# A change to a kernel

A Trainium2 kernel in raw Bass. Each change is traced through the code before it is run; then its result is given, and at the end why.

## The inputs

From the reference program:

~~~python
kernel_name = 'mk_adaln_d2_jaxref_r8_b4b77e'
~~~

The reference program's inputs, by name, type and shape:

~~~text
L0_attn_x: float32 [4, 1024, 128]
L0_attn_qkv_w: float32 [128, 384]
L0_attn_qkv_b: float32 [384]
L0_attn_out_w: float32 [128, 128]
L0_attn_out_b: float32 [128]
L0_attn_norm1_w: float32 [128]
L0_attn_norm2_w: float32 [128]
L0_attn_mlp_w1: float32 [128, 512]
L0_attn_mlp_b1: float32 [512]
L0_attn_mlp_w2: float32 [512, 128]
L0_attn_mlp_b2: float32 [128]
L0_ffn_router_w: float32 [8, 128]
L0_ffn_router_bias: float32 [8]
L0_ffn_sw1: float32 [128, 256]
L0_ffn_sw3: float32 [128, 256]
L0_ffn_sw2: float32 [256, 128]
L0_ffn_ew1: float32 [8, 128, 128]
L0_ffn_ew2: float32 [8, 128, 128]
L0_c: float32 [4, 128]
L0_wmod: float32 [128, 768]
L1_attn_Wq: float32 [128, 128]
L1_attn_Wk: float32 [128, 128]
L1_attn_Wv: float32 [128, 128]
L1_attn_Wo: float32 [128, 128]
L1_attn_Wg: float32 [128, 128]
L1_attn_bg: float32 [128]
L1_ffn_Wqkv: float32 [6, 128, 3072]
L1_ffn_q_scale: float32 [6, 64]
L1_ffn_k_scale: float32 [6, 64]
L1_ffn_Wo: float32 [6, 1024, 128]
L1_ffn_ln_g: float32 [6, 128]
L1_ffn_ln_b: float32 [6, 128]
L1_ffn_W1: float32 [6, 128, 682]
L1_ffn_b1: float32 [6, 682]
L1_ffn_W2: float32 [6, 341, 128]
L1_ffn_b2: float32 [6, 128]
L1_c: float32 [4, 128]
L1_wmod: float32 [128, 768]
~~~

## The kernel

This version passes the check below. Parts that the changes do not touch are left out, as marked.

~~~python
from contextlib import ExitStack
import concourse.bass as bass
from concourse import mybir
F32 = mybir.dt.float32
BF16 = mybir.dt.bfloat16
ALU = mybir.AluOpType
ACT = mybir.ActivationFunctionType
AX = mybir.AxisListType
ds = bass.ds
P = 128
B, L, C = 4, 1024, 128
N = B * L
TPB = L // P
NT = N // P
GW = 512
NG = N // GW
GPB = L // GW
HEADS = 16
HD = C // HEADS
VW = 32
F_MLP = 4 * C // P
EXPERTS = 8
SHARED = 256 // P
DEPTH = 6
DH = 64
INNER = HEADS * DH
PAIRS = HEADS // 2
WIN = 32
NWIN = P // WIN
KEYS = 2 * WIN
HALO = WIN
DIN = int(C * 4 * 2 / 3)
CH = [(0, 128), (128, 128), (256, DIN - 256)]
# ... lines 34 to 39 stand in the diff
    with ctx:
        def sb(name, shape, dt=F32, scope=ctx):
            return scope.enter_context(nc.sbuf_tensor(name, shape, dt))
        primed = []
        def sem(name):
            return ctx.enter_context(nc.semaphore(name))
        def step(name):
            primed.append(sem(name))
            return primed[-1]
        X = sb("X", [P, N])
        H = sb("H", [P, N])
        XSA = sb("XSA", [P, B * XSW])
        XSF = sb("XSF", [P, B * XSW])
        Wqkv = sb("Wqkv", [P, 3 * INNER])
# ... lines 54 to 60 left out
        ident = sb("ident", [P, P])
# ... lines 62 to 139 left out
        rope = sb("rope", [P, 2, TPB, 2 * DH], scope=late)
        ropel = sb("ropel", [P, 2, TPB, 2 * DH], scope=late)
        wmask = sb("wmask", [P, 2, GW], BF16, scope=late)
        identh = sb("identh", [P, P], BF16, scope=late)
# ... lines 144 to 156 stand in the diff
        pE = sb("pE", [P, INNER], scope=work)
        pT = sb("pT", [P, PAIRS, P], scope=work)
# ... lines 159 to 165 stand in the diff
        fx = sb("fx", [P, 2, GW], scope=ffn)
        gl = sb("gl", [P, 3, GW], scope=ffn)
        hg = sb("hg", [P, 3, GW], scope=ffn)
        ffn.close()
        late.close()
        PS = ctx.enter_context(nc.psum_tensor("PS", [P, 8, GW], F32))
        s_load = sem("s_load")
        s_load2 = sem("s_load2")
        s_wa = sem("s_wa")
        s_wf = sem("s_wf")
        s_out = sem("s_out")
# ... lines 177 to 182 stand in the diff
        n_mean, n_xc, n_sq, n_var = step("n_mean"), step("n_xc"), step("n_sq"), step("n_var")
        n_ve, n_ln, n_r, n_used, n_out = step("n_ve"), step("n_ln"), step("n_r"), step("n_used"), step("n_out")
        a_ht, a_qk, a_qf, a_kf = step("a_ht"), step("a_qk"), step("a_qf"), step("a_kf")
        a_abs, a_exp, a_ln, a_qsp = sem("a_abs"), step("a_exp"), step("a_ln"), step("a_qsp")
# ... lines 187 to 192 left out
        d_y, d_h2, d_x = step("d_y"), step("d_h2"), step("d_x")
        e_lg, e_sg, e_sgt, e_s, e_dve = step("e_lg"), step("e_sg"), step("e_sgt"), step("e_s"), step("e_dve")
        e_comb, e_cT, e_cTs = step("e_comb"), step("e_cT"), step("e_cTs")
        e_u, e_act, e_mul, e_down, e_y, e_x = (step("e_u"), step("e_act"), step("e_mul"), step("e_down"),
# ... lines 197 to 208 stand in the diff
        t_s, t_max, t_sub, t_exp = step("t_s"), step("t_max"), step("t_sub"), step("t_exp")
        t_pT, t_pTc, t_o, t_orec, t_on = (step("t_pT"), step("t_pTc"), step("t_o"), step("t_orec"),
                                          step("t_on"))
        t_oT, t_oTc, t_y, t_h, t_xs = step("t_oT"), step("t_oTc"), step("t_y"), step("t_h"), step("t_xs")
        h_u, h_act, h_hg, h_y, h_h, h_xs = (step("h_u"), step("h_act"), step("h_hg"), step("h_y"),
                                            step("h_h"), step("h_xs"))
        loads = [
# ... lines 216 to 222 left out
            (wr[:, :], a["router_wT"]), (rbias[:, :], a["router_bias"].broadcast_to([P, EXPERTS])),
            (sw1[:, :], a["sw1"]), (sw3[:, :], a["sw3"]), (sw2[:, :, :], a["sw2"]),
# ... lines 225 to 232 stand in the diff
            sp.dma_start(Wqkv[:, :], a["Wqkv"][ds(l, 1), :, :].rearrange("o p n -> (o p) n")).then_inc(s_wa, 16)
            sp.dma_start(Wo6[:, :, :], a["Wo"][ds(l, 1), :, :, :].rearrange("o p c n -> (o p) c n")).then_inc(s_wa, 16)
            sp.dma_start(qks[:, :, :], a["qks"][ds(l, 1), :, :].broadcast_to([P, 2, DH])).then_inc(s_wa, 16)
        def load_ffn(sp, l):
            sp.dma_start(W1[:, :], a["W1"][ds(l, 1), :, :].rearrange("o p n -> (o p) n")).then_inc(s_wf, 16)
            sp.dma_start(W2[:, :, :], a["W2"][ds(l, 1), :, :, :].rearrange("o p c n -> (o p) c n")).then_inc(s_wf, 16)
            sp.dma_start(lncol[:, :], a["lncol"][ds(l, 1), :, :].rearrange("o p n -> (o p) n")).then_inc(s_wf, 16)
            sp.dma_start(b1col[:, :], a["b1col"][ds(l, 1), :, :].rearrange("o p n -> (o p) n")).then_inc(s_wf, 16)
            sp.dma_start(b2col[:, :], a["b2col"][ds(l, 1), :, :].rearrange("o p n -> (o p) n")).then_inc(s_wf, 16)
        def wait_apart(eng, semaphore, value):
            eng.wait_ge(semaphore, value)
            eng.sem_inc(s_apart, 1)
        def end_phase(eng, n):
            eng.drain().then_inc(s_phase, 1)
            wait_apart(eng, s_phase, 4 * n + 4)
# ... lines 248 to 251 left out
        LN_MLP, ST_MLP = NG, 2 * NG
        LN_MOE, ST_MOE = NG, 3 * NG
        LN_PREP1, ST_PREP1 = 2 * NG, 4 * NG
        LN_WO1, ST_WO1 = 3 * NG, 5 * NG
        LN_FFN, ST_FFN = 4 * NG, 6 * NG
        def mean_pe(pe, src, u, bank):
            pe.wait_ge(n_xc, u + 1)
            pe.matmul(PS[:, bank, :], onesm[:, :], src, start=True, stop=True).then_inc(n_mean, 1)
        def centre_dve(dve, src, u, su, bank):
            dve.wait_ge(n_mean, u + 2)
            dve.wait_ge(n_used, su + 1)
            dve.tensor_tensor(xc[:, :], src, PS[:, bank, :], ALU.subtract).then_inc(n_xc, 1)
        def square_act(act, src, su):
            act.wait_ge(n_var, su + 1)
            act.activation(sq[:, :], src, ACT.Square).then_inc(n_sq, 1)
        def var_pe(pe, su, bank):
            pe.wait_ge(n_sq, su + 2)
            pe.wait_ge(n_ve, su + 1)
            pe.matmul(PS[:, bank, :], onesm[:, :], sq[:, :], start=True, stop=True).then_inc(n_var, 1)
        def eps_dve(dve, su, bank, eps):
# ... lines 272 to 278 stand in the diff
            act.wait_ge(n_ln, su + 2)
            act.activation(rs[:, :], rs[:, :], ACT.Exp, scale=-0.5).then_inc(n_r, 1)
        def affine_dve(dve, dst, u, su, scale, shift):
            dve.wait_ge(n_r, su + 2)
            dve.wait_ge(n_out, u + 1)
            dve.tensor_tensor(xn[:, :], xc[:, :], rs[:, :], ALU.mult).then_inc(n_used, 1)
            dve.wait_ge(n_used, su + 2)
            dve.tensor_scalar(dst, xn[:, :], scale, shift, ALU.mult, ALU.add).then_inc(n_out, 1)
# ... lines 287 to 293 left out
        def la_pe(pe, i, n, cosine):
# ... lines 295 to 311 left out
            for q in range(4):
                mm = pe.matmul(PS[:, 2 + q, :], kf[:, :], Qbd[:, 4 * q:4 * q + 4, :].rearrange("p h t -> p (h t)"),
                               start=True, stop=True)
            mm.then_inc(a_s, 1)
# ... lines 316 to 324 left out
            for h in range(HEADS):
                r = VW * (h % 4)
                mm = pe.matmul(PS[r:r + VW, 6, (h // 4) * P:(h // 4 + 1) * P], vaug[:, h, :], Pm[:, h, :],
# ... lines 328 to 331 left out
            for c in range(kinds):
                mm = pe.matmul(PS[:, 0, c * w:(c + 1) * w], ktok[:, c, :], vaug[:, :, 0:HD + 1], start=True, stop=True)
# ... lines 334 to 336 left out
            for q in range(4):
                mm = pe.transpose(PS[:, 7, q * P:(q + 1) * P], oT[:, q, :], ident[:, :])
# ... lines 339 to 371 left out
        def la_dve(dve, i, n, cosine):
# ... lines 373 to 401 left out
            dve.tensor_tensor(Pm[:, :, :], PS[:, 2:6, :].rearrange("p b (h t) -> p (b h) t", t=P),
                              cmask[:, 0 if cosine else 1, :].unsqueeze(1).broadcast_to([P, HEADS, P]),
                              ALU.mult).then_inc(a_pm, 1)
            dve.wait_ge(a_st, n + 2)
            new = stnew[:, 0:kinds, :, :].rearrange("p c h v -> p (c h) v")
            dve.tensor_tensor(new, PS[:, 0, 0:kinds * w].rearrange("p (h v) -> p h v", v=HD + 1),
                              hm9[:, 0:kinds * HEADS, :], ALU.mult).then_inc(a_stm, 1)
            dve.wait_ge(a_stm, n + 2)
            sums = state[:, 0:kinds, :, 0:HD + 1].rearrange("p c h v -> p (c h) v")
            dve.tensor_tensor(sums, sums, new, ALU.add).then_inc(a_state, 1)
            dve.wait_ge(a_ot, n + 2)
            o = PS[:, 7, :].rearrange("p (h v) -> p h v", v=VW)
            dve.tensor_scalar(nrm[:, :], o[:, :, HD], 1e-6, None, ALU.add).then_inc(a_nrm, 1)
# ... lines 415 to 417 left out
            dve.tensor_tensor(ctxt[:, :].rearrange("p (h d) -> p h d", d=HD), o[:, :, 0:HD],
                              rec[:, :].unsqueeze(2).broadcast_to([P, HEADS, HD]), ALU.mult).then_inc(a_ctx, 1)
# ... lines 420 to 423 left out
        def mlp_a_pe(pe, g):
            pe.wait_ge(d_h, g + 1)
            pe.matmul(PS[:, 2, :], wo0[:, :], group(XSA, g), start=True, stop=True).then_inc(d_wo, 1)
            var_pe(pe, ST_MLP + g, 1)
        def mlp_b_pe(pe, g):
            pe.wait_ge(n_used, ST_MLP + g + 2)
# ... lines 430 to 434 left out
            for f in range(F_MLP):
                pe.wait_ge(d_act, F_MLP * g + f + 2)
                mm = pe.matmul(PS[:, 7, :], mw2[:, f, :], hidm[:, f, :], start=(f == 0), stop=(f == F_MLP - 1))
            mm.then_inc(d_y, 1)
# ... lines 439 to 445 stand in the diff
                act.wait_ge(d_y, g + 1)
                act.activation(hidm[:, f, :], PS[:, 3 + f, :], ACT.Gelu_apprx_tanh,
                               bias=cols0[:, 4 + f:5 + f]).then_inc(d_act, 1)
        def mlp_a_dve(dve, g):
            su = ST_MLP + g
            dve.wait_ge(d_wo, g + 2)
            dve.scalar_tensor_tensor(group(H, g), PS[:, 2, :], cols0[:, 0:1], group(H, g), ALU.add, ALU.add).then_inc(d_h, 1)
# ... lines 453 to 455 left out
            dve.scalar_tensor_tensor(hin[:, ds(g % 2, 1), :], group(H, g).unsqueeze(1), cols0[:, 2:3],
                                     rs[:, :].unsqueeze(1), ALU.mult, ALU.mult).then_inc(n_used, 1)
        def mlp_b_dve(dve, g):
            dve.wait_ge(d_y, g + 2)
            dve.scalar_tensor_tensor(group(H, g), PS[:, 7, :], cols0[:, 3:4], group(H, g), ALU.add, ALU.add).then_inc(d_h2, 1)
            dve.wait_ge(d_h2, g + 2)
            dve.scalar_tensor_tensor(group(X, g), group(H, g), modcol(0, GATE_A, g), group(X, g),
                                     ALU.mult, ALU.add).then_inc(d_x, 1)
        ITEMS = SHARED + EXPERTS
        def moe_router_pe(pe, g):
            pe.wait_ge(n_out, LN_MOE + g + 2)
            pe.wait_ge(e_cTs, g + 1)
            pe.matmul(PS[0:EXPERTS, 2, :], wr[:, :], hin[:, ds(g % 2, 1), :], start=True, stop=True).then_inc(e_lg, 1)
            wait_apart(pe, e_sg, g + 2)
            for t in range(4):
                mm = pe.transpose(PS[:, 2, t * EXPERTS:(t + 1) * EXPERTS], sgT[:, t * P:(t + 1) * P],
                                  ident[0:EXPERTS, 0:EXPERTS])
            mm.then_inc(e_sgt, 1)
        def moe_weights_pe(pe, g):
            pe.wait_ge(e_comb, g + 2)
            for t in range(4):
                mm = pe.transpose(PS[0:EXPERTS, 2, t * P:(t + 1) * P], comb[:, t, :], ident[:, :])
            mm.then_inc(e_cT, 1)
        def moe_up_pe(pe, g, k):
            c = ITEMS * g + k
            pe.wait_ge(e_mul, c)
            if k < SHARED:
                first, second, rhs2 = sw1[:, k * P:(k + 1) * P], sw3[:, k * P:(k + 1) * P], hin[:, ds(g % 2, 1), :]
            else:
                first, second, rhs2 = ew1[:, k - SHARED, :], esel[:, k - SHARED, :], combT[:, :]
# ... lines 486 to 500 left out
        def moe_mul_dve(dve, g, k):
# ... lines 502 to 504 left out
            dve.tensor_tensor(hid2[:, k % 2, :], hid[:, k % 2, :], PS[:, 5 + k % 2, :], ALU.mult).then_inc(e_mul, 1)
        ROUTE = 12
        def moe_route_dve(dve, g):
# ... lines 508 to 532 left out
            dve.tensor_tensor(gsel[:, :, :], ssel[:, :, :], den[:, 3, :].unsqueeze(2).broadcast_to([P, 4, EXPERTS]), ALU.mult)
            link(dve.tensor_tensor(gelse[:, :, :], selm[:, :, :], den[:, 4, :].unsqueeze(2).broadcast_to([P, 4, EXPERTS]), ALU.mult))
            assert k[0] == ROUTE
# ... lines 536 to 582 stand in the diff
                    mm = pe.matmul(PS[WIN * w:WIN * (w + 1), bank, at * VB_W:(at + 1) * VB_W],
                                   pT[:, p, WIN * w:WIN * (w + 1)], Vbd[:, w, p, :], start=True, stop=True)
# ... lines 585 to 611 stand in the diff
                    mm = pe.matmul(PS[WIN * w:WIN * (w + 1), 6 + p // 4, (p % 4) * P:(p % 4 + 1) * P],
# ... lines 613 to 643 stand in the diff
                for hd in range(2):
                    ins = act.activation(Vbd[64 * hd:64 * hd + KEYS, w, :, hd * DH:(hd + 1) * DH],
                                         v[:, :, hd * DH:(hd + 1) * DH], ACT.Copy)
            return ins
        def vc_act(act, i, n):
            act.wait_ge(t_o, n + 1)
            act.wait_ge(t_va, n + 2)
            v_windows(act, 0, (1, 3)).then_inc(t_vac, 1)
            act.wait_ge(t_vb, n + 2)
            v_windows(act, 2, (0, 2)).then_inc(t_vbc, 1)
# ... lines 654 to 671 stand in the diff
            dve.wait_ge(s_wa, 16 * loads_a * (l + 1))
            dve.tensor_tensor(ropel[:, 0, :, :], rope[:, 0, :, :],
                              qks[:, :, :].rearrange("p k d -> p (k d)").unsqueeze(1).broadcast_to([P, TPB, 2 * DH]), ALU.mult)
# ... lines 675 to 680 left out
            ins.then_inc(t_rope, 1)
            dve.wait_ge(t_rope, l + 2)
        def softmax_dve(dve, i, n):
            dve.wait_ge(t_s, n + 2)
            dve.tensor_reduce(smax[:, :], heads(two_banks(6), KEYS), AX.X, ALU.max).then_inc(t_max, 1)
            dve.wait_ge(t_max, n + 2)
            dve.wait_ge(t_exp, n + 1)
            dve.tensor_tensor(heads(ssub[:, :], KEYS), heads(two_banks(6), KEYS),
# ... lines 689 to 728 stand in the diff
                ins = dve.reciprocal(orec[:, 2 * p0:2 * (p0 + cnt)].rearrange("p (c s) -> p c s", s=2), o[:, :, 2 * DH:VB_W])
            ins.then_inc(t_orec, 1)
            dve.wait_ge(t_orec, n + 2)
            dve.wait_ge(t_oT, n + 1)
            for p0, cnt, o in spans:
                for s in range(2):
                    ins = dve.tensor_tensor(
                        On[:, :].rearrange("p (c d) -> p c d", d=2 * DH)[:, p0:p0 + cnt, s * DH:(s + 1) * DH],
                        o[:, :, s * DH:(s + 1) * DH],
                        orec[:, :].rearrange("p (c s) -> p c s", s=2)[:, p0:p0 + cnt, s:s + 1].broadcast_to([P, cnt, DH]), ALU.mult)
            ins.then_inc(t_on, 1)
        def resid_dve(dve, i, n):
# ... lines 741 to 821 stand in the diff
            pe.wait_ge(n_out, LN_FFN + n + 2)
            for c in range(3):
                c0, m = CH[c]
# ... lines 825 to 830 left out
        def ff_down_pe(pe, g, n):
            for c in range(3):
                c0, m = CH[c]
                pe.wait_ge(h_hg, 3 * n + c + 2)
                mm = pe.matmul(PS[:, 2, :], W2[0:m, c, :], hg[0:m, c, :], start=(c == 0), stop=(c == 2))
            mm.then_inc(h_y, 1)
        def ff_act(act, g, n):
            for c in range(3):
                c0, m = CH[c]
# ... lines 840 to 842 left out
        def ff_mul_dve(dve, g, n):
            for c in range(3):
                c0, m = CH[c]
                dve.wait_ge(h_act, 3 * n + c + 2)
                dve.wait_ge(h_y, n + 1)
                dve.scalar_tensor_tensor(hg[0:m, c, :], PS[0:m, 5 + c, :], b1col[0:m, c:c + 1], gl[0:m, c, :],
                                         ALU.add, ALU.mult).then_inc(h_hg, 1)
        def ff_h_dve(dve, g, n):
            dve.wait_ge(h_y, n + 2)
            dve.scalar_tensor_tensor(group(H, g), PS[:, 2, :], b2col[:, 0:1], group(H, g), ALU.add, ALU.add).then_inc(h_h, 1)
# ... lines 853 to 862 left out
        def ff_pool(pool, g, n):
            off = xs_off(pool, g)
# ... lines 865 to 878 left out
        def ff_first_pe(pe, g, n):
            ff_mean_pe(pe, g, n)
            var_pe(pe, ST_FFN + n, 1)
        def ff_sq_act(act, g, n):
            act.wait_ge(n_xc, LN_FFN + n + 2)
# ... lines 884 to 896 stand in the diff
        def ff_body_dve(dve, g, n, more):
            if more:
# ... lines 899 to 905 left out
        def _(sp):
# ... lines 907 to 913 left out
            for dst, src in late_loads:
                sp.dma_start(dst, src).then_inc(s_load2, 16)
# ... lines 916 to 920 left out
            with sp.Fori(0, NG) as g:
                sp.wait_ge(f_x, g + NG + 2)
                sp.dma_start(out[:, ds(g * GW, GW)], group(X, g)).then_inc(s_out, 16)
            sp.wait_ge(s_out, 16 * NG)
        @block.tensor
        def _(pe):
            pe.wait_ge(s_load, 16 * len(loads))
            pe.wait_ge(s_silu, 1)
            for k in range(2):
                for j in range(6):
                    o = (6 * k + j) * B
                    mm = pe.matmul(PS[:, 0, o:o + B], wmod[:, k, j * C:(j + 1) * C], scT[:, k, :], start=True, stop=True)
# ... lines 933 to 970 left out
            with pe.Fori(0, NG) as g:
# ... lines 972 to 974 left out
                mean_pe(pe, group(X, g), LN_WO1 + g, 0)
                var_pe(pe, ST_WO1 + g, 1)
            end_phase(pe, PH_WO1)
# ... lines 978 to 984 stand in the diff
                groups(pe, l, ff_first_pe, ff_body_pe)
                end_phase(pe, PH_LAYERS + 2 * l + 1)
        @block.scalar
# ... lines 988 to 993 stand in the diff
                square_act(act, xc[:, :], ST_PREP0 + 2 * g)
                rsqrt_act(act, ST_PREP0 + 2 * g)
# ... lines 996 to 1006 left out
            mlp_b_act(act, NG - 1)
            end_phase(act, PH_MLP)
# ... lines 1009 to 1015 stand in the diff
                for k in range(ITEMS):
                    moe_act(act, g, k)
            end_phase(act, PH_MOE)
# ... lines 1019 to 1027 stand in the diff
            end_phase(act, PH_ATT1)
            with act.Fori(0, NG) as g:
                act.wait_ge(n_xc, LN_WO1 + g + 2)
                square_act(act, xc[:, :], ST_WO1 + g)
                rsqrt_act(act, ST_WO1 + g)
# ... lines 1033 to 1038 stand in the diff
                groups(act, l, ff_first_act, ff_body_act)
                end_phase(act, PH_LAYERS + 2 * l + 1)
        @block.gpsimd
        def _(pool):
# ... lines 1043 to 1063 left out
            with pool.Fori(0, NG) as g:
                off = xs_off(pool, g)
# ... lines 1066 to 1082 left out
        def _(dve):
# ... lines 1084 to 1126 left out
            with dve.Fori(0, NG) as g:
# ... lines 1128 to 1136 left out
                dve.scalar_tensor_tensor(group(X, g), PS[:, 7, :], modcol(0, GATE_B, g), group(X, g),
                                         ALU.mult, ALU.add).then_inc(e_x, 1)
# ... lines 1139 to 1150 left out
            with dve.Fori(0, NG) as g:
                u, su = LN_WO1 + g, ST_WO1 + g
                dve.wait_ge(f_wo, g + 2)
                dve.scalar_tensor_tensor(group(X, g), PS[:, 2, :], modcol(1, GATE_A, g), group(X, g),
                                         ALU.mult, ALU.add).then_inc(f_x, 1)
                dve.wait_ge(f_x, g + 2)
                centre_dve(dve, group(X, g), u, su, 0)
                eps_dve(dve, su, 1, 1e-5)
                affine_dve(dve, group(H, g), u, su, modcol(1, SCALE_B, g), modcol(1, SHIFT_B, g))
# ... lines 1160 to 1165 stand in the diff
                end_phase(dve, PH_LAYERS + 2 * l)
                dve.wait_ge(s_wf, 16 * loads_f * (l + 1))
                groups(dve, l, ff_first_dve, ff_body_dve)
                end_phase(dve, PH_LAYERS + 2 * l + 1)
            with dve.Fori(0, NG) as g:
                dve.scalar_tensor_tensor(group(X, g), group(H, g), modcol(1, GATE_B, g), group(X, g),
# ... lines 1172 to 1180 stand in the diff
    k["hm9"] = np.broadcast_to(np.tile(k["hmask"], (1, 2))[:, :, None], (P, 2 * HEADS, HD + 1)).astype(f)
    causal = (rows[None, :] >= rows[:, None])
    diff = (rows[None, :] - rows[:, None]) * (np.pi / 2 / L)
# ... lines 1184 to 1193 left out
    half = np.arange(0, DH, 2)
    freq = np.arange(L)[:, None] / 10000.0 ** (half / DH)[None]
    freq = np.concatenate([freq, freq], 1)
    base = (half + 0.4 * DH) / (1.4 * DH)
# ... lines 1198 to 1211 stand in the diff
    import concourse.bacc as bacc
    from concourse import mybir as mb
    from concourse.bass_utils import run_bass_kernel_spmd as run
# ... lines 1215 to 1247 left out
    w2 = np.zeros((DEPTH, 3, P, C), np.float32)
    b1 = np.zeros((DEPTH, P, 6), np.float32)
    for c, (c0, m) in enumerate(CH):
# ... lines 1251 to 1262 left out
~~~

## The check

Each version is built for the chip and then run in the instruction-level simulator with its race detector on. The run must end, and the outputs must be finite and agree with the reference within bounds. A version can fail by a data race, a semaphore race, a deadlock, NaN or inf, wrong values, a read of memory that it has not written, or a refusal by the build. The simulator fills memory that was never written with NaN and refuses most reads of bytes that still belong to an earlier tile.

## Change 1, to the kernel above

~~~diff
--- before.py
+++ after.py
@@ -34,6 +34,7 @@
 XSW = HALO + L + 4
 QK_SCALE = 8.0
 NEG = -3.0e38
+LOG_EXP = "natural_log_exp_and_others"
 VB_W = 2 * DH + 2
 def build(nc, a, out):
     ctx = ExitStack()
@@ -144,13 +145,15 @@
         kbd = sb("kbd", [P, PAIRS, 2, HALO + P], scope=late)
         Vbd = sb("Vbd", [P, NWIN, PAIRS, VB_W], scope=late)
         work = ExitStack()
-        xt = sb("xt", [P, HALO + P], scope=work)
+        xt = sb("xt", [P, P], scope=work)
+        xv = sb("xv", [P, HALO + P], scope=work)
         sqk = sb("sqk", [P, 2, INNER], scope=work)
         ss = sb("ss", [P, 2, HEADS], scope=work)
         ssm = sb("ssm", [P, 2, HEADS], scope=work)
         rqk = sb("rqk", [P, 2, HEADS], scope=work)
         qkn = sb("qkn", [P, 2, INNER], scope=work)
         m1 = sb("m1", [P, 2, INNER], scope=work)
+        m2 = sb("m2", [P, 2, INNER], scope=work)
         qT = sb("qT", [P, PAIRS, P], scope=work)
         smax = sb("smax", [P, HEADS], scope=work)
         ssub = sb("ssub", [P, INNER], scope=work)
@@ -159,7 +162,6 @@
         orec = sb("orec", [P, HEADS], scope=work)
         On = sb("On", [P, INNER], scope=work)
         OTs = sb("OTs", [P, PAIRS, P], scope=work)
-        m2 = sqk
         rot = m1
         work.close()
         ffn = ExitStack()
@@ -177,6 +179,7 @@
         s_const = sem("s_const")
         s_phase = sem("s_phase")
         s_apart = sem("s_apart")
+        s_cast = sem("s_cast")
         s_silu = sem("s_silu")
         s_modps = sem("s_modps")
         s_mod = sem("s_mod")
@@ -197,12 +200,10 @@
                                                step("e_y"), step("e_x"))
         g_ps, g_out = step("g_ps"), step("g_out")
         f_wo, f_x, f_xs = step("f_wo"), step("f_x"), step("f_xs")
-        t_rope, t_xt, t_q, t_k = step("t_rope"), step("t_xt"), step("t_q"), step("t_k")
-        t_sqq, t_sqk, t_redq, t_redk = step("t_sqq"), step("t_sqk"), step("t_redq"), step("t_redk")
-        t_smq, t_smk, t_rq, t_rk = step("t_smq"), step("t_smk"), step("t_rq"), step("t_rk")
-        t_lnq, t_lnk = step("t_lnq"), step("t_lnk")
-        t_nq, t_nk, t_m, t_rotq, t_rotk = (step("t_nq"), step("t_nk"), step("t_m"), step("t_rotq"),
-                                           step("t_rotk"))
+        t_rope, t_xt, t_xv, t_q, t_k = step("t_rope"), step("t_xt"), step("t_xv"), step("t_q"), step("t_k")
+        t_sqq, t_sqk, t_red, t_sm = step("t_sqq"), step("t_sqk"), step("t_red"), step("t_sm")
+        t_ln, t_root, t_nq, t_nk = step("t_ln"), step("t_root"), step("t_nq"), step("t_nk")
+        t_mq, t_mk, t_rotq, t_rotk = step("t_mq"), step("t_mk"), step("t_rotq"), step("t_rotk")
         t_va, t_vb, t_vac, t_vbc = step("t_va"), step("t_vb"), step("t_vac"), step("t_vbc")
         t_qT, t_kT, t_qTc, t_kTc, t_halo = (step("t_qT"), step("t_kT"), step("t_qTc"), step("t_kTc"),
                                             step("t_halo"))
@@ -225,8 +226,8 @@
             (ew1[:, :, :], a["ew1"]), (ew2[:, :, :], a["ew2"]), (wl1[:, :, :], a["wl1"]),
             (bg1[:, :], a["bg1"]), (esel[:, :, :], a["esel"]), (low[:, :, :], a["low"]),
         ]
-        late_loads = [(rope[:, :, :, :], a["rope"]), (wmask[:, :, :], a["wmask"]),
-                      (identh[:, :], a["identh"])]
+        wmask32 = m1
+        late_loads = [(rope[:, :, :, :], a["rope"]), (wmask32[:, :, 0:GW], a["wmask"])]
         loads_a = 3
         loads_f = 5
         def load_attention(sp, l):
@@ -272,7 +273,9 @@
             dve.wait_ge(n_var, su + 2)
             dve.wait_ge(n_r, su + 1)
             dve.tensor_scalar(ve[:, :], PS[:, bank, :], eps, None, ALU.add).then_inc(n_ve, 1)
-        def rsqrt_act(act, su):
+        def rsqrt_act(act, su, switch=False):
+            if switch:
+                act.preload_act_table_set(LOG_EXP)
             act.wait_ge(n_ve, su + 2)
             act.wait_ge(n_used, su + 1)
             act.activation(rs[:, :], ve[:, :], ACT.Ln).then_inc(n_ln, 1)
@@ -439,7 +442,7 @@
         def mlp_a_act(act, g):
             act.wait_ge(d_h, g + 2)
             square_act(act, group(H, g), ST_MLP + g)
-            rsqrt_act(act, ST_MLP + g)
+            rsqrt_act(act, ST_MLP + g, switch=True)
         def mlp_b_act(act, g):
             for f in range(F_MLP):
                 act.wait_ge(d_up, F_MLP * g + f + 2)
@@ -536,47 +539,45 @@
             dve.tensor_tensor(comb[:, :, :], gsel[:, :, :], gelse[:, :, :], ALU.add).then_inc(e_comb, 1)
             dve.wait_ge(e_cT, g + 2)
             dve.tensor_copy(combT[0:EXPERTS, :], PS[0:EXPERTS, 2, :]).then_inc(e_cTs, 1)
-        def xt_pool(pool, i, n):
-            off = pool.snap((i // TPB) * XSW + (i % TPB) * P)
-            wait_apart(pool, t_vb, n + 1)
-            pool.tensor_copy(xt[:, :], XSA[:, ds(off, HALO + P)]).then_inc(t_xt, 1)
-        def two_banks(first, width=GW):
+        def two_banks(first):
             return PS[:, first:first + 2, :].rearrange("p b n -> p (b n)")
-        def qk_pe(pe, i, n):
+        def column(eng, i, at):
+            off = (i // TPB) * XSW + (i % TPB) * P + at
+            return off if isinstance(i, int) else eng.snap(off)
+        def project(pe, bank, x, kind):
+            for j in range(2):
+                c0 = kind * INNER + j * GW
+                mm = pe.matmul(PS[:, bank + j, :], x, Wqkv[:, c0:c0 + GW], start=True, stop=True)
+            return mm
+        def qk_pe(pe, i, n, older):
             pe.wait_ge(t_xt, n + 2)
-            pe.wait_ge(t_qTc, n + 1)
-            for j in range(2):
-                mm = pe.matmul(PS[:, j, :], xt[:, HALO:HALO + P], Wqkv[:, j * GW:(j + 1) * GW], start=True, stop=True)
-            mm.then_inc(t_q, 1)
-            pe.wait_ge(t_kTc, n + 1)
-            for j in range(2):
-                mm = pe.matmul(PS[:, 2 + j, :], xt[:, HALO:HALO + P], Wqkv[:, INNER + j * GW:INNER + (j + 1) * GW],
-                               start=True, stop=True)
-            mm.then_inc(t_k, 1)
-        def v_pe(pe, i, n):
-            pe.wait_ge(t_nq, n + 2)
-            for j in range(2):
-                mm = pe.matmul(PS[:, j, :], xt[:, HALO:HALO + P], Wqkv[:, 2 * INNER + j * GW:2 * INNER + (j + 1) * GW],
-                               start=True, stop=True)
-            mm.then_inc(t_va, 1)
-            pe.wait_ge(t_nk, n + 2)
-            for j in range(2):
-                mm = pe.matmul(PS[:, 2 + j, :], xt[:, 0:P], Wqkv[:, 2 * INNER + j * GW:2 * INNER + (j + 1) * GW],
-                               start=True, stop=True)
-            mm.then_inc(t_vb, 1)
+            pe.wait_ge(t_nq, n + 1)
+            project(pe, 0, xt[:, :], 0).then_inc(t_q, 1)
+            if older:
+                pe.wait_ge(t_on, n - 3 + 2)
+            pe.wait_ge(t_nk, n + 1)
+            project(pe, 2, xt[:, :], 1).then_inc(t_k, 1)
+        def v_pe(pe, i, n, newer):
+            pe.wait_ge(t_xv, n + 2)
+            if newer:
+                pe.wait_ge(t_nq, n + 2 + 2)
+            project(pe, 0, xv[:, HALO:HALO + P], 2).then_inc(t_va, 1)
+            if newer:
+                pe.wait_ge(t_nk, n + 2 + 2)
+            project(pe, 2, xv[:, 0:P], 2).then_inc(t_vb, 1)
         def eight_transposes(pe, bank, src):
             for j in range(8):
                 mm = pe.transpose(PS[:, bank + j // 4, (j % 4) * P:(j % 4 + 1) * P], src(j), ident[:, :])
             return mm
         def pT_pe(pe, i, n):
             pe.wait_ge(t_exp, n + 2)
-            pe.wait_ge(t_h, n + 1)
-            eight_transposes(pe, 4, lambda j: pE[:, j * P:(j + 1) * P]).then_inc(t_pT, 1)
-        OB = [(5, 0), (5, 1), (6, 0), (6, 1), (6, 2), (7, 0), (7, 1), (7, 2)]
+            eight_transposes(pe, 6, lambda j: pE[:, j * P:(j + 1) * P]).then_inc(t_pT, 1)
+        OB = [(3, 0), (3, 1), (4, 0), (4, 1), (4, 2), (5, 0), (5, 1), (5, 2)]
         def pv_pe(pe, i, n):
             pe.wait_ge(t_pTc, n + 2)
             pe.wait_ge(t_vac, n + 2)
             pe.wait_ge(t_vbc, n + 2)
+            pe.wait_ge(t_h, n + 1)
             for p in range(PAIRS):
                 bank, at = OB[p]
                 for w in range(NWIN):
@@ -585,27 +586,27 @@
             mm.then_inc(t_o, 1)
         def oT_pe(pe, i, n):
             pe.wait_ge(t_on, n + 2)
-            eight_transposes(pe, 6, lambda j: On[:, j * P:(j + 1) * P]).then_inc(t_oT, 1)
-        def qkT_pe(pe, i, n):
-            pe.wait_ge(t_rotq, n + 2)
-            pe.wait_ge(t_vac, n + 2)
-            eight_transposes(pe, 0, lambda j: rot[:, 0, j * P:(j + 1) * P]).then_inc(t_qT, 1)
-            pe.wait_ge(t_rotk, n + 2)
-            pe.wait_ge(t_vbc, n + 2)
-            eight_transposes(pe, 2, lambda j: rot[:, 1, j * P:(j + 1) * P]).then_inc(t_kT, 1)
+            eight_transposes(pe, 4, lambda j: On[:, j * P:(j + 1) * P]).then_inc(t_oT, 1)
         def wo_pe(pe, i, n):
             pe.wait_ge(t_oTc, n + 2)
-            pe.wait_ge(t_pTc, n + 2)
             for c in range(PAIRS):
                 mm = pe.matmul(PS[:, 4, 0:P], Wo6[:, c, :], OTs[:, c, :], start=(c == 0), stop=(c == PAIRS - 1))
             mm.then_inc(t_y, 1)
+        def qkT_pe(pe, i, n, older):
+            pe.wait_ge(t_rotq, n + 2)
+            pe.wait_ge(t_pTc, n + 1)
+            eight_transposes(pe, 6, lambda j: rot[:, 0, j * P:(j + 1) * P]).then_inc(t_qT, 1)
+            pe.wait_ge(t_rotk, n + 2)
+            if older:
+                pe.wait_ge(t_h, n - 2 + 2)
+            eight_transposes(pe, 4, lambda j: rot[:, 1, j * P:(j + 1) * P]).then_inc(t_kT, 1)
         def s_pe(pe, i, n):
-            pe.wait_ge(t_oTc, n + 1)
-            first = pe.snap((i % TPB + TPB - 1) // TPB)
+            first = (i % TPB + TPB - 1) // TPB
+            first = first if isinstance(i, int) else pe.snap(first)
+            pe.wait_ge(t_qTc, n + 2)
             for j in range(2):
                 pe.matmul(PS[:, 6 + j, :], identh[:, :], wmask[:, ds(first, 1), :], start=True, stop=False,
                           skip_group_check=True)
-            pe.wait_ge(t_qTc, n + 2)
             pe.wait_ge(t_kTc, n + 2)
             for p in range(PAIRS):
                 for w in range(NWIN):
@@ -613,31 +614,26 @@
                                    qT[:, p, WIN * w:WIN * (w + 1)], kbd[:, p, :, WIN * w:WIN * w + KEYS],
                                    start=False, stop=(p % 4 == 3), skip_group_check=True)
             mm.then_inc(t_s, 1)
-        def first_half_pe(pe, i, n):
-            qk_pe(pe, i, n)
-        def sqq_act(act, i, n):
-            act.wait_ge(t_q, n + 2)
-            act.wait_ge(t_rotk, n + 1)
-            act.wait_ge(t_rotq, n + 1)
-            act.activation(sqk[:, 0, :], two_banks(0), ACT.Square).then_inc(t_sqq, 1)
-        def sqk_act(act, i, n):
-            act.wait_ge(t_k, n + 2)
-            act.activation(sqk[:, 1, :], two_banks(2), ACT.Square).then_inc(t_sqk, 1)
-        def root_act(act, i, n, k):
-            sm, ln, root, used = ((t_smq, t_lnq, t_rq, t_nq), (t_smk, t_lnk, t_rk, t_nk))[k]
-            act.wait_ge(sm, n + 2)
-            act.wait_ge(used, n + 1)
-            act.activation(rqk[:, k, :], ssm[:, k, :], ACT.Ln).then_inc(ln, 1)
-            act.wait_ge(ln, n + 2)
-            act.activation(rqk[:, k, :], rqk[:, k, :], ACT.Exp, scale=-0.5).then_inc(root, 1)
         def exp_act(act, i, n):
             act.wait_ge(t_sub, n + 2)
             act.wait_ge(t_pT, n + 1)
             act.activation(pE[:, :], ssub[:, :], ACT.Exp).then_inc(t_exp, 1)
+        def sq_act(act, i, n):
+            act.wait_ge(t_q, n + 2)
+            act.wait_ge(t_red, n + 1)
+            act.activation(sqk[:, 0, :], two_banks(0), ACT.Square).then_inc(t_sqq, 1)
+            act.wait_ge(t_k, n + 2)
+            act.activation(sqk[:, 1, :], two_banks(2), ACT.Square).then_inc(t_sqk, 1)
+        def root_act(act, i, n):
+            act.wait_ge(t_sm, n + 2)
+            act.wait_ge(t_nk, n + 1)
+            act.activation(rqk[:, :, :], ssm[:, :, :], ACT.Ln).then_inc(t_ln, 1)
+            act.wait_ge(t_ln, n + 2)
+            act.activation(rqk[:, :, :], rqk[:, :, :], ACT.Exp, scale=-0.5).then_inc(t_root, 1)
         def pTc_act(act, i, n):
             act.wait_ge(t_pT, n + 2)
             act.wait_ge(t_o, n + 1)
-            act.activation(pT[:, :, :].rearrange("p c t -> p (c t)"), two_banks(4), ACT.Copy).then_inc(t_pTc, 1)
+            act.activation(pT[:, :, :].rearrange("p c t -> p (c t)"), two_banks(6), ACT.Copy).then_inc(t_pTc, 1)
         def v_windows(act, bank, windows):
             for half, w in enumerate(windows):
                 v = PS[64 * half:64 * half + KEYS, bank:bank + 2, :].rearrange("p b (c d) -> p (b c) d", d=2 * DH)
@@ -654,18 +650,17 @@
         def oTc_act(act, i, n):
             act.wait_ge(t_oT, n + 2)
             act.wait_ge(t_y, n + 1)
-            act.activation(OTs[:, :, :].rearrange("p c t -> p (c t)"), two_banks(6), ACT.Copy).then_inc(t_oTc, 1)
+            act.activation(OTs[:, :, :].rearrange("p c t -> p (c t)"), two_banks(4), ACT.Copy).then_inc(t_oTc, 1)
         def qkTc_act(act, i, n):
+            act.wait_ge(t_qT, n + 2)
             act.wait_ge(t_s, n + 1)
-            act.activation(kbd[:, :, :, 0:HALO], kbd[:, :, :, P:P + HALO], ACT.Copy).then_inc(t_halo, 1)
-            act.wait_ge(t_qT, n + 2)
-            act.activation(qT[:, :, :].rearrange("p c t -> p (c t)"), two_banks(0), ACT.Copy).then_inc(t_qTc, 1)
+            act.activation(qT[:, :, :].rearrange("p c t -> p (c t)"), two_banks(6), ACT.Copy).then_inc(t_qTc, 1)
             act.wait_ge(t_kT, n + 2)
             act.wait_ge(t_halo, n + 2)
             act.activation(kbd[0:DH, :, 0, HALO:HALO + P],
-                           PS[0:DH, 2:4, :].rearrange("p b (c t) -> p (b c) t", t=P), ACT.Copy)
+                           PS[0:DH, 4:6, :].rearrange("p b (c t) -> p (b c) t", t=P), ACT.Copy)
             act.activation(kbd[DH:2 * DH, :, 1, HALO:HALO + P],
-                           PS[DH:2 * DH, 2:4, :].rearrange("p b (c t) -> p (b c) t", t=P), ACT.Copy).then_inc(t_kTc, 1)
+                           PS[DH:2 * DH, 4:6, :].rearrange("p b (c t) -> p (b c) t", t=P), ACT.Copy).then_inc(t_kTc, 1)
         def heads(ap, width):
             return ap.rearrange("p (h d) -> p h d", d=width)
         def rope_dve(dve, l):
@@ -689,40 +684,35 @@
                               smax[:, :].unsqueeze(2).broadcast_to([P, HEADS, KEYS]), ALU.subtract).then_inc(t_sub, 1)
         def red_dve(dve, i, n):
             dve.wait_ge(t_sqq, n + 2)
-            dve.wait_ge(t_smq, n + 1)
-            dve.tensor_reduce(ss[:, 0, :], heads(sqk[:, 0, :], DH), AX.X, ALU.add).then_inc(t_redq, 1)
             dve.wait_ge(t_sqk, n + 2)
-            dve.wait_ge(t_smk, n + 1)
-            dve.tensor_reduce(ss[:, 1, :], heads(sqk[:, 1, :], DH), AX.X, ALU.add).then_inc(t_redk, 1)
+            dve.wait_ge(t_sm, n + 1)
+            dve.tensor_reduce(ss[:, :, :], sqk[:, :, :].rearrange("p k (h d) -> p k h d", d=DH), AX.X, ALU.add).then_inc(t_red, 1)
+            dve.wait_ge(t_red, n + 2)
+            dve.wait_ge(t_ln, n + 1)
+            dve.tensor_scalar(ssm[:, :, :], ss[:, :, :], 1e-24, None, ALU.max).then_inc(t_sm, 1)
         def scale_dve(dve, i, n):
-            for k, (root, done) in enumerate(((t_rq, t_nq), (t_rk, t_nk))):
-                dve.wait_ge(root, n + 2)
-                dve.wait_ge(t_m, n + 1)
+            dve.wait_ge(t_root, n + 2)
+            for k, (read, done) in enumerate(((t_mq, t_nq), (t_mk, t_nk))):
+                dve.wait_ge(read, n + 1)
                 dve.tensor_tensor(heads(qkn[:, k, :], DH), heads(two_banks(2 * k), DH),
                                   rqk[:, k, :].unsqueeze(2).broadcast_to([P, HEADS, DH]), ALU.mult).then_inc(done, 1)
         def rotate_dve(dve, i, n):
-            T = dve.snap(i % TPB) if not isinstance(i, int) else i % TPB
-            dve.wait_ge(t_nk, n + 2)
-            dve.wait_ge(t_redk, n + 2)
-            dve.wait_ge(t_kT, n + 1)
+            T = i % TPB if isinstance(i, int) else dve.snap(i % TPB)
             half = DH // 2
-            def table(c):
-                return ropel[:, c, ds(T, 1), :].rearrange("p o (k d) -> p (o k) d", k=2)\
-                    .unsqueeze(2)
-            full = [P, 2, HEADS, DH]
-            part = [P, 2, HEADS, half]
-            v = qkn[:, :, :].rearrange("p k (h d) -> p k h d", d=DH)
-            w1 = m1[:, :, :].rearrange("p k (h d) -> p k h d", d=DH)
-            w2 = m2[:, :, :].rearrange("p k (h d) -> p k h d", d=DH)
-            dve.tensor_tensor(w1, v, table(0).broadcast_to(full), ALU.mult)
-            dve.tensor_tensor(w2[:, :, :, 0:half], v[:, :, :, half:DH], table(1)[:, :, :, 0:half].broadcast_to(part), ALU.mult)
-            dve.tensor_tensor(w2[:, :, :, half:DH], v[:, :, :, 0:half], table(1)[:, :, :, half:DH].broadcast_to(part),
-                              ALU.mult).then_inc(t_m, 1)
+            for k, (given, used, done) in enumerate(((t_nq, t_qT, t_mq), (t_nk, t_kT, t_mk))):
+                def table(c, d0, d1):
+                    return ropel[:, c, ds(T, 1), k * DH + d0:k * DH + d1].broadcast_to([P, HEADS, d1 - d0])
+                dve.wait_ge(given, n + 2)
+                dve.wait_ge(used, n + 1)
+                v, w1, w2 = heads(qkn[:, k, :], DH), heads(m1[:, k, :], DH), heads(m2[:, k, :], DH)
+                dve.tensor_tensor(w1, v, table(0, 0, DH), ALU.mult)
+                dve.tensor_tensor(w2[:, :, 0:half], v[:, :, half:DH], table(1, 0, half), ALU.mult)
+                dve.tensor_tensor(w2[:, :, half:DH], v[:, :, 0:half], table(1, half, DH), ALU.mult).then_inc(done, 1)
         def onorm_dve(dve, i, n):
             dve.wait_ge(t_o, n + 2)
             p0 = 0
             spans = []
-            for bank, cnt in ((5, 2), (6, 3), (7, 3)):
+            for bank, cnt in ((3, 2), (4, 3), (5, 3)):
                 spans.append((p0, cnt, PS[:, bank, 0:cnt * VB_W].rearrange("p (c v) -> p c v", v=VB_W)))
                 p0 += cnt
             for p0, cnt, o in spans:
@@ -741,81 +731,97 @@
             dve.wait_ge(t_y, n + 2)
             h = H[:, ds(i * P, P)]
             dve.tensor_tensor(h, h, PS[:, 4, 0:P], ALU.add).then_inc(t_h, 1)
-        def floor_pool(pool, i, n):
-            for k, (red, sm, ln) in enumerate(((t_redq, t_smq, t_lnq), (t_redk, t_smk, t_lnk))):
-                pool.wait_ge(red, n + 2)
-                wait_apart(pool, ln, n + 1)
-                pool.tensor_scalar(ssm[:, k, :], ss[:, k, :], 1e-24, 1.0 / (QK_SCALE * QK_SCALE) if k == 0 else 1.0,
-                                   ALU.max, ALU.mult).then_inc(sm, 1)
+        def xt_pool(pool, i, n):
+            off = column(pool, i, HALO)
+            wait_apart(pool, t_k, n + 1)
+            pool.tensor_copy(xt[:, :], XSA[:, ds(off, P)]).then_inc(t_xt, 1)
+        def xv_pool(pool, i, n):
+            off = column(pool, i, 0)
+            wait_apart(pool, t_vb, n + 1)
+            pool.tensor_copy(xv[:, :], XSA[:, ds(off, HALO + P)]).then_inc(t_xv, 1)
+            wait_apart(pool, t_xv, n + 2)
+        def halo_pool(pool, i, n):
+            wait_apart(pool, t_s, n + 1)
+            pool.tensor_copy(kbd[:, :, :, 0:HALO], kbd[:, :, :, P:P + HALO]).then_inc(t_halo, 1)
         def rotate_pool(pool, i, n):
-            pool.wait_ge(t_m, n + 2)
-            pool.tensor_tensor(rot[:, 0, :], m1[:, 0, :], m2[:, 0, :], ALU.add).then_inc(t_rotq, 1)
-            pool.tensor_tensor(rot[:, 1, :], m1[:, 1, :], m2[:, 1, :], ALU.add).then_inc(t_rotk, 1)
+            for k, (given, done) in enumerate(((t_mq, t_rotq), (t_mk, t_rotk))):
+                pool.wait_ge(given, n + 2)
+                pool.tensor_tensor(rot[:, k, :], m1[:, k, :], m2[:, k, :], ALU.add).then_inc(done, 1)
+            wait_apart(pool, t_rotk, n + 2)
         def shift_copies(pool, dst, off, src, done, n):
             w = src.shape[-1]
             pool.tensor_copy(dst[0:64, ds(off, w)], src[0:64, :])
             pool.tensor_copy(dst[64:128, ds(off + 1, w)], src[64:128, :]).then_inc(done, 1)
             wait_apart(pool, done, n + 2)
         def xs_pool(pool, i, n):
-            off = pool.snap((i // TPB) * XSW + (i % TPB) * P + HALO) if not isinstance(i, int) else \
-                (i // TPB) * XSW + (i % TPB) * P + HALO
+            off = column(pool, i, HALO)
             wait_apart(pool, t_h, n + 2)
             shift_copies(pool, XSF, off, H[:, ds(i * P, P)], t_xs, n)
-        def att_pe(pe, i, n, new, old):
-            if new:
-                qk_pe(pe, i, n)
-            if old:
-                pT_pe(pe, i - 1, n - 1)
-                pv_pe(pe, i - 1, n - 1)
-            if new:
-                v_pe(pe, i, n)
-            if old:
-                oT_pe(pe, i - 1, n - 1)
-            if new:
-                qkT_pe(pe, i, n)
-            if old:
-                wo_pe(pe, i - 1, n - 1)
-            if new:
-                s_pe(pe, i, n)
-        def att_act(act, i, n, new, old):
-            if new:
-                sqq_act(act, i, n)
-            if old:
-                exp_act(act, i - 1, n - 1)
-            if new:
-                root_act(act, i, n, 0)
-                sqk_act(act, i, n)
-                root_act(act, i, n, 1)
-            if old:
-                pTc_act(act, i - 1, n - 1)
-            if new:
-                vc_act(act, i, n)
-            if old:
-                oTc_act(act, i - 1, n - 1)
-            if new:
-                qkTc_act(act, i, n)
-        def att_dve(dve, i, n, new, old):
-            if old:
-                softmax_dve(dve, i - 1, n - 1)
-            if new:
+        def att_pe(pe, i, n, A, B_, C_, D):
+            if D:
+                pv_pe(pe, i - 3, n - 3)
+            if A:
+                qk_pe(pe, i, n, D)
+            if C_:
+                pT_pe(pe, i - 2, n - 2)
+            if D:
+                oT_pe(pe, i - 3, n - 3)
+                wo_pe(pe, i - 3, n - 3)
+            if B_:
+                qkT_pe(pe, i - 1, n - 1, D)
+            if C_:
+                v_pe(pe, i - 2, n - 2, A)
+            if B_:
+                s_pe(pe, i - 1, n - 1)
+        def att_act(act, i, n, A, B_, C_, D):
+            if C_:
+                exp_act(act, i - 2, n - 2)
+            if A:
+                sq_act(act, i, n)
+            if C_:
+                pTc_act(act, i - 2, n - 2)
+            if D:
+                oTc_act(act, i - 3, n - 3)
+            if A:
+                root_act(act, i, n)
+            if B_:
+                qkTc_act(act, i - 1, n - 1)
+            if C_:
+                vc_act(act, i - 2, n - 2)
+        def att_dve(dve, i, n, A, B_, C_, D):
+            if C_:
+                softmax_dve(dve, i - 2, n - 2)
+            if D:
+                onorm_dve(dve, i - 3, n - 3)
+            if B_:
+                rotate_dve(dve, i - 1, n - 1)
+            if A:
                 red_dve(dve, i, n)
+            if D:
+                resid_dve(dve, i - 3, n - 3)
+            if A:
                 scale_dve(dve, i, n)
-                rotate_dve(dve, i, n)
-            if old:
-                onorm_dve(dve, i - 1, n - 1)
-                resid_dve(dve, i - 1, n - 1)
-        def att_pool(pool, i, n, new, old):
-            if new:
-                xt_pool(pool, i, n)
-                floor_pool(pool, i, n)
-                rotate_pool(pool, i, n)
-            if old:
-                xs_pool(pool, i - 1, n - 1)
+        def att_pool(pool, i, n, A, B_, C_, D):
+            if isinstance(i, int) and i == 0:
+                xt_pool(pool, 0, n)
+            if C_:
+                xv_pool(pool, i - 2, n - 2)
+            if B_:
+                halo_pool(pool, i - 1, n - 1)
+                rotate_pool(pool, i - 1, n - 1)
+            if D:
+                xs_pool(pool, i - 3, n - 3)
+            if not isinstance(i, int) or i + 1 < NT:
+                xt_pool(pool, i + 1, n + 1)
         def tiles(eng, l, body):
-            body(eng, 0, l * NT, True, False)
-            with eng.Fori(1, NT) as i:
-                body(eng, i, l * NT + i, True, True)
-            body(eng, NT, l * NT + NT, False, True)
+            def peeled(i):
+                body(eng, i, l * NT + i, *(s <= i < NT + s for s in range(4)))
+            for i in range(3):
+                peeled(i)
+            with eng.Fori(3, NT - 1) as i:
+                body(eng, i, l * NT + i, True, True, True, True)
+            for i in range(NT - 1, NT + 3):
+                peeled(i)
         def ff_mean_pe(pe, g, n):
             mean_pe(pe, XSF[:, ds(xs_group(XSF, g), GW)], LN_FFN + n, 0)
         def ff_up_pe(pe, g, n):
@@ -884,13 +890,13 @@
             square_act(act, xc[:, :], ST_FFN + n)
         def ff_first_act(act, g, n):
             ff_sq_act(act, g, n)
-            rsqrt_act(act, ST_FFN + n)
+            rsqrt_act(act, ST_FFN + n, switch=True)
         def ff_body_act(act, g, n, more):
             if more:
                 ff_sq_act(act, g + 1, n + 1)
             ff_act(act, g, n)
             if more:
-                rsqrt_act(act, ST_FFN + n + 1)
+                rsqrt_act(act, ST_FFN + n + 1, switch=True)
         def ff_first_dve(dve, g, n):
             ff_norm_dve(dve, g, n, 0)
             ff_norm_dve(dve, g, n, 1)
@@ -978,7 +984,7 @@
             end_phase(pe, PH_ZERO)
             with pe.Fori(0, DEPTH) as l:
                 pe.wait_ge(s_wa, 16 * loads_a * (l + 1))
-                pe.wait_ge(s_load2, 16 * len(late_loads))
+                pe.wait_ge(s_cast, 1)
                 tiles(pe, l, att_pe)
                 end_phase(pe, PH_LAYERS + 2 * l)
                 pe.wait_ge(s_wf, 16 * loads_f * (l + 1))
@@ -988,6 +994,7 @@
         def _(act):
             act.wait_ge(s_load, 16 * len(loads))
             act.activation(scT[:, :, :], cT[:, :, :], ACT.Silu).then_inc(s_silu, 1)
+            act.preload_act_table_set(LOG_EXP)
             end_phase(act, PH_MOD)
             with act.Fori(0, NG) as g:
                 act.wait_ge(n_xc, LN_PREP0 + g + 2)
@@ -1009,7 +1016,7 @@
             with act.Fori(0, NG) as g:
                 act.wait_ge(n_xc, LN_MOE + g + 2)
                 square_act(act, xc[:, :], ST_MOE + g)
-                rsqrt_act(act, ST_MOE + g)
+                rsqrt_act(act, ST_MOE + g, switch=True)
                 act.wait_ge(e_lg, g + 2)
                 act.wait_ge(e_sgt, g + 1)
                 act.activation(sgT[:, :], PS[0:EXPERTS, 2, :], ACT.Sigmoid).then_inc(e_sg, 1)
@@ -1019,9 +1026,10 @@
             with act.Fori(0, NG) as g:
                 act.wait_ge(n_xc, LN_PREP1 + g + 2)
                 square_act(act, xc[:, :], ST_PREP1 + g)
-                rsqrt_act(act, ST_PREP1 + g)
+                rsqrt_act(act, ST_PREP1 + g, switch=True)
                 act.wait_ge(g_ps, g + 2)
                 act.activation(group(H, g), PS[:, 2, :], ACT.Sigmoid, bias=bg1[:, 0:1]).then_inc(g_out, 1)
+            act.preload_act_table_set(LOG_EXP)
             end_phase(act, PH_PREP1)
             with act.Fori(0, NT) as i:
                 la_act(act, i, i + NT, False)
@@ -1033,6 +1041,7 @@
             end_phase(act, PH_WO1)
             end_phase(act, PH_ZERO)
             with act.Fori(0, DEPTH) as l:
+                act.preload_act_table_set(LOG_EXP)
                 tiles(act, l, att_act)
                 end_phase(act, PH_LAYERS + 2 * l)
                 act.wait_ge(s_wf, 16 * loads_f * (l + 1))
@@ -1160,6 +1169,9 @@
             end_phase(dve, PH_WO1)
             end_phase(dve, PH_ZERO)
             dve.wait_ge(s_load2, 16 * len(late_loads))
+            dve.tensor_copy(identh[:, :], ident[:, :])
+            dve.tensor_copy(wmask[:, :, :], wmask32[:, :, 0:GW]).then_inc(s_cast, 1)
+            dve.wait_ge(s_cast, 1)
             with dve.Fori(0, DEPTH) as l:
                 rope_dve(dve, l)
                 tiles(dve, l, att_dve)
@@ -1172,9 +1184,8 @@
                                          ALU.mult, ALU.add).then_inc(f_x, 1)
 def constants():
     import numpy as np
-    from ml_dtypes import bfloat16
     f = np.float32
-    k = {"ident": np.eye(P, dtype=f), "identh": np.eye(P, dtype=f).astype(bfloat16)}
+    k = {"ident": np.eye(P, dtype=f)}
     k["onesm"] = np.full((P, P), 1.0 / P, f)
     rows = np.arange(P)
     k["hmask"] = (rows[:, None] // HD == np.arange(HEADS)[None]).astype(f)
@@ -1198,14 +1209,15 @@
     scale = base[None] ** ((np.arange(L) - L // 2) / (WIN // 2))[:, None]
     scale = np.concatenate([scale, scale], 1)
     sign = np.where(np.arange(DH) < DH // 2, -1.0, 1.0)[None]
-    t = np.stack([np.concatenate([np.cos(freq) * scale, np.cos(freq) / scale], 1),
-                  np.concatenate([np.sin(freq) * scale * sign, np.sin(freq) / scale * sign], 1)])
+    scale_q = scale * QK_SCALE
+    t = np.stack([np.concatenate([np.cos(freq) * scale_q, np.cos(freq) / scale], 1),
+                  np.concatenate([np.sin(freq) * scale_q * sign, np.sin(freq) / scale * sign], 1)])
     k["rope"] = np.ascontiguousarray(t.reshape(2, TPB, P, 2 * DH).transpose(2, 0, 1, 3)).astype(f)
     q, j = rows[:, None] % WIN, np.arange(KEYS)[None]
     seen = (j >= q) & (j <= q + WIN)
     first = seen & ~((rows[:, None] < WIN) & (j < WIN))
     m = np.stack([first, seen], 1)
-    k["wmask"] = np.where(np.tile(m, (1, 1, GW // KEYS)), 0.0, NEG).astype(f).astype(bfloat16)
+    k["wmask"] = np.where(np.tile(m, (1, 1, GW // KEYS)), 0.0, NEG).astype(f)
     return k
 def kernel(**inputs):
     import numpy as np
~~~

### Trace

1. Hunks in order.
- `LOG_EXP` names a table set.
- `xt` shrinks to [P,128]; `xv` [P,160] and a real `m2` [P,2,1024] are added in scope `work`.
- `m2 = sqk` goes; `rot = m1` stays.
- `s_cast` is new; the `t_*` list is rebuilt (`t_xv`, `t_red`, `t_sm`, `t_ln`, `t_root`, `t_mq`, `t_mk`).
- `wmask32 = m1` is a landing buffer for an fp32 mask; `identh` is no longer loaded.
- `rsqrt_act` gains `switch`.
- PE: q/k/v helpers are rewritten; P transposes go to banks 6-7, the PV output to 3-5, O transposes to 4-5, q transposes to 6-7, k transposes to 4-5.
- ACT and DVE helpers follow those banks; the halo copy moves to Pool.
- `tiles` becomes a four-stage pipeline: three peeled trips, `Fori(3, NT-1)`, four peeled trips.
- Table preloads are added, `s_cast` gates PE, and DVE casts the mask.
- QK_SCALE moves into the rope table.

2. Pipeline trips. NT = 32. `peeled(i)` passes `s <= i < 32+s` for s = 0..3. i=0: A; i=1: A,B; i=2: A,B,C; 3..30: all; 31: all; 32: B,C,D; 33: C,D; 34: D. Every stage runs 32 times per layer. `xt_pool` runs for 0 at i=0, then i+1 at each trip; the loop's last trip, i=30, gives 31, and peeled 31 fails `i + 1 < NT`. That is 32 copies.

3. Semaphore convention. `step` semaphores appear in `primed`, so they start at 1: `n+2` means item n is done and `n+1` means item n-1 is done. n = l*32+i. With `Fori` over l, `i - 3` and `n - 3` are expressions, while peeled i stays an int, so `column` and `s_pe` handle both.

4. Does `i=0` of `att_pool` order the trip correctly? Pool: xt(0), then xt(1), which waits `t_k >= 2`, the k projection of tile 0. PE `qk_pe(0)` waits `t_xt >= 2`, then `t_nq >= 1` and `t_nk >= 1`, all met. Both projections run. ACT `sq_act(0)` waits t_q and t_k. DVE red and scale follow root. Trip 0 ends.

5. Trip 1. PE: `qk_pe(1)` waits `t_nq >= 2`, scale of 0 done. Then `qkT_pe(0)` waits `t_rotq >= 2`. Pool B: `halo_pool(0)` waits `t_s >= 1`; `rotate_pool(0)` waits `t_mq >= 2`. DVE order at trip 1: rotate(0), red(1), scale(1). ACT: sq(1), root(1), qkTc(0). Root(1) waits `t_sm`, from red(1), after rotate(0), which needs only `t_nq`, `t_nk >= 2` and `t_qT`, `t_kT >= 1`. PE then does qkT(0) and s(0), which waits for `t_qTc` and `t_kTc`; ACT reaches them after root(1). No loop of waits.

6. Trip 3, PE order: pv(0), qk(3), pT(1), oT(0), wo(0), qkT(2), v(1), s(2).
- pv(0) waits `t_pTc >= 2`, `t_vac >= 2`, `t_vbc >= 2`; these come from trip 2 (pT(0), pTc(0), v(0), vc(0)).
- At trip 2, v_pe(0) with newer waits `t_nq >= 4`, n+2+2 = scale of tile 2, DVE's last action in trip 2. DVE trip 2: softmax(0), rotate(1), red(2), scale(2). Softmax(0) needs `t_s >= 2`, from trip 1. Scale(2) needs root(2), after ACT's exp(0), sq(2), pTc(0). pTc needs pT(0), which PE issues after qk(2) and needs exp(0). It flows.
- qk(3), older: k waits `t_on >= 2` (n-3+2 = 2), so onorm(0) is done with bank 3. DVE: softmax(1), onorm(0), rotate(2), red(3), resid(0), scale(3). onorm(0) waits `t_o` from pv(0), already issued. Its `t_oT >= 1` is met.
- resid(0) waits `t_y >= 2`, from wo(0) after oTc(0). ACT: exp(1), sq(3), pTc(1), oTc(0), root(3). sq(3) needs q and k of 3; k needs onorm(0), early on DVE. oTc(0) needs oT(0), which needs pT(1), which needs exp(1), which needs softmax(1). All earlier. The cycle question closes.

7. PSUM banks. Banks 0-1: q(n) written after `t_nq >= n+1`, but also v(n-3) lived there from the previous trip; is v(i-3)'s reader `vc_act` done before q(i)? pv(i-3) precedes on PE with `pe.wait_ge(t_vac, n + 2)` and `t_vbc`. Under D that closes it. In trips 0-2 no v precedes, except layer 2 on, where the end barrier drains. Good.
- Bank 3 for PV: `t_vbc` of that tile shows v in 2-3 was copied, and q/k of the tile two later were scaled before v wrote (`newer`). In trip 32, A is false, so `v_pe(30)` has newer false. Banks 0-1 then last held q(31), written at trip 31, plus v(29) at trip 31, which waited `t_nq >= 31+2` and `t_nk`. pv(29) at trip 32 waited t_vac and t_vbc and wrote bank 3; v(30) writes banks 2-3 over pv(29). oT(29) on PE precedes v(30) in trip 32 and waits `t_on`. Closed.

8. Banks 4-5. pv(i-3) waits `t_h >= (n-3)+1`, resid of tile i-4, so bank 4 is free of y. But k transposes of tile i-2 were also put in 4-5 on the previous trip, read by `qkTc_act(i-2)`. s_pe(i-2) in the previous trip waited `t_kTc`, before pv. At trip 34 nothing new intervenes. oT waits `t_on`; wo waits `t_oTc`. qkT's k half, older, waits `t_h >= n-2+2` with n the B tile: tile (i-1)-2 = i-3. Correct.

9. Banks 6-7. Order: pT(i-2), then q transposes (i-1), then s(i-1), read by softmax at the next trip, then pT(i-1). pT waits `t_exp >= n+2`, implying softmax read the scores. q transposes wait `t_pTc >= n+1`, tile i-2. s waits `t_qTc`. Mask matmul starts, then accumulation with start=False; each bank has one opening matmul over all 128 partitions. At trip 1 q transposes(0) wait `t_pTc >= 1`. Closed.

10. SBUF reuse. `xv`: waits `t_vb`. `xt`: waits `t_k`, implying q too. `sqk`: `t_red >= n+1`. `ss`: `t_sm`. `ssm`: `t_ln`. `rqk`: root waits `t_nk >= n+1`, whose PE-independent DVE order includes nq. `qkn`: scale waits `t_mq`, `t_mk` at n+1; DVE rotate(i-1) came first. `m1` as rot: rewrite waits `t_qT`, `t_kT` at n+1. `m2`: Pool read it before `t_rotq`, and the transposes waited on that. In-place add `rot = m1` is elementwise. `rotate_dve`'s two unsignalled writes retire before the third on strict FIFO VectorE.

11. qT/kbd. qTc waits `t_s >= n+1`. The halo copy reads the tail of the previous tile's kbd: `t_s >= n+1` implies `t_kTc` of n-1 through PE. ACT's write waits `t_halo >= n+2`. The first of kbd's two ACT writes carries no increment, but ACT is strict FIFO and the second signals. At tile 0 the halo reads kbd initialised in the unprinted PH_ZERO code; that part is left out.

12. Pool ordering. xs(i-3) waits `t_h`, then xt(i+1) waits `t_k >= i+2`. Does PE qk(i) need xt(i), put at the end of trip i-1 behind `xs(i-4)`, behind resid(i-4) in trip i-1? Yes, that is already served. v(i-2) needs xv at the trip's start; its `t_vb` wait is on v(i-3), earlier. Does rotate_pool(i-1) wait for DVE rotate(i-1), which follows onorm(i-3)? Also clear. At the layer's end xs(31) at trip 34 ends Pool, before the barrier.

13. Semaphore races. Pool's `wait_apart` increments `s_apart` after waits, as elsewhere. On `t_rotk` two increments come from the same engine for different k on different semaphores. `halo_pool` has no trailing wait before rotate_pool, but they touch different buffers, and each core keeps its partitions. `xt_pool` after `shift_copies` has none either, writing xt only.

14. Constant staging. `wmask32` = m1 takes [P,2,512] fp32 within [P,2,1024]. Its DMA time is gated by unprinted SP lines, 907 to 913, that served the late region before. `m1` is in scope `work`, closed before `ffn` opens, so that scope shares space with FFN buffers; those are first used after the casts. DVE casts after `s_load2` and waits `s_cast`; PE waits `s_cast >= 1`. Is m1 rewritten only by rotate on DVE after this? No, `rotate_pool` on Pool writes it too, as `rot`, but behind `t_mq` and `t_mk`, so both come after `dve.wait_ge(s_cast, 1)`. The identh copy precedes the signalled copy in FIFO. `len(late_loads)` is 2 for the DVE count.

15. Space. `work` grows by m2, 8192 bytes, and xv, 640, less 128 for xt: 8704 bytes per partition. The total cannot be formed, because lines 62 to 139 are left out. wmask stays BF16.

16. Values. QK_SCALE: previously ssm for q was scaled by 1/64, giving a root eight times larger; now cos and sin for q carry 8. Equal. Floor 1e-24 before the scaling is unchanged. NEG = -3.0e38 in bf16 stays finite, as rounding goes to about 3.0e38. The rope table is multiplied with qks in `ropel` linearly. `table(c, d0, d1)` is [P,1,w] broadcast to [P,16,w], legal.

17. Tables. `preload_act_table_set` before Ln covers Ln and Exp; Square and Copy are filler functions. The Trainium skill confirms `natural_log_exp_and_others` holds both. Preloads carry no semaphore and touch no tensor. The FFN `switch` calls come before the wait, with Gelu-type functions reloaded for the next ACTIVATE by the compiler.

18. Weighing. No wait is circular and every bank's reuse closes. The riskiest new access is the PV output in bank 3 against k and v, closed by `pe.wait_ge(t_on, n - 3 + 2)` in `qk_pe` and by `pe.wait_ge(t_vbc, n + 2)` in `pv_pe`. Remaining doubt is the unseen space total and the unseen SP gate on the m1 landing. The forecast is a pass.

Verdict before the run: it passes the check (chance of passing: 77 in 100).

### Result

The version passed the check.

## Why change 1 passed

A near version failed with a data race:

~~~text
RaceCondition: Serialization hazard (Pool instruction with Q7 core 4 reading SBUF partitions 64-79 then Pool instruction with Q7 core 0 reading SBUF partitions 64-79): the earlier instruction is Pool instruction #1102 and engine Pool is only synchronized with Pool instructions through #1098 when the current instruction issues; two Q7 cores both reading, or both writing, the same 16 SBUF partitions at the same time can corrupt data and hang the Pool engine (seen on trn2 hardware). Make the Pool engine wait for the earlier instruction's completion before it issues the current one.
Earlier instruction:
[cut]
~~~

From that version to this one:

~~~diff
--- before.py
+++ after.py
@@ -578,4 +578,5 @@
             pe.wait_ge(t_vac, n + 2)
             pe.wait_ge(t_vbc, n + 2)
+            pe.wait_ge(t_h, n + 1)
             for p in range(PAIRS):
                 bank, at = OB[p]
@@ -739,4 +740,5 @@
             wait_apart(pool, t_vb, n + 1)
             pool.tensor_copy(xv[:, :], XSA[:, ds(off, HALO + P)]).then_inc(t_xv, 1)
+            wait_apart(pool, t_xv, n + 2)
         def halo_pool(pool, i, n):
             wait_apart(pool, t_s, n + 1)
@@ -746,4 +748,5 @@
                 pool.wait_ge(given, n + 2)
                 pool.tensor_tensor(rot[:, k, :], m1[:, k, :], m2[:, k, :], ALU.add).then_inc(done, 1)
+            wait_apart(pool, t_rotk, n + 2)
         def shift_copies(pool, dst, off, src, done, n):
             w = src.shape[-1]
~~~

The weakest place is `shift_copies` on Pool. Its second copy reads `src[64:128, :]`. Q7 cores are counted from the operand's start partition, so core 0 reads partitions 64-79 there, while core 4 reads them in a copy or add that starts at partition 0. Two cores both reading, or both writing, the same 16 partitions need a wait or an explicit drain between the instructions; the message states this rule and asks for the wait.

`xs_pool` waits on `t_h` first. In the old order PE ran `qkT_pe(i)`, which waits on `t_rotk`, before `wo_pe(i - 1)`, so `t_h` implied that the Pool adds were done. Now `wo_pe` of tile i-3 precedes `qkT_pe` of tile i-1, and that protection is gone.

`wait_apart(pool, t_rotk, n + 2)` replaces it in trips with a B stage. At i=33 only C and D run, so `xv_pool` leads straight into `xs_pool`, and `wait_apart(pool, t_xv, n + 2)` holds there.

The near version lacks both lines. It also lacks `pe.wait_ge(t_h, n + 1)` in `pv_pe`, which guards PSUM bank 4 and is not what this Pool message reports. Its message names core 4, then core 0, both reading 64-79, with Pool synchronized only through #1098 and the earlier instruction #1102. The pair is likely a `rotate_pool` add, or else the halo copy or the `xv` copy, followed by the second shift copy.

On a chip. No chip run of this version is shown, and a pass in the simulator leaves that open.

The trace in hindsight. The forecast was right, but the Pool risk was closed on a wrong ground. Step 13's "each core keeps its partitions" holds for `halo_pool` and `rotate_pool`, which both start at partition 0, but not for `shift_copies`: core 0 serves partitions 64-79 in the copy of `src[64:128, :]`, and core 4 serves them in a full-height one. Step 13 is false at "On `t_rotk` two increments": each tile raises `t_rotq` once and `t_rotk` once. It is also false where it says that `xt_pool` after `shift_copies` has no wait: `shift_copies` ends with `wait_apart(pool, done, n + 2)`. Step 4 is false at "DVE red and scale follow root": `root_act` waits on `t_sm`, which `red_dve` raises, so only scale follows root.

Steps 6 to 9 carried the forecast with the wait cycles and bank reuse; their counts hold. Step 12 traced Pool's progress, not its core overlap.

Step 17 rested on a guess that Square is a filler function. Steps 11, 14 and 15 rested on left-out lines; the pass settles the halo, the landing buffer and the space for the check.

To carry over. When Pool work is reordered around a copy that starts at partition 64, list each full-height Pool instruction before it, in the loop and in every peeled trip, and find the wait on its completion. A wait on another engine's semaphore serves only while that engine's order still implies the Pool work is done.
